# A change to a kernel

A Trainium2 kernel in raw Bass for eight cores. Each change is traced through the code before it is run; then its result is given, and at the end why.

## The inputs

From the reference program:

~~~python
kernel_name = 'mk_seq_preln_d1_jaxref_1024_e4e988'
~~~

The reference program's inputs, by name, type and shape, before any split over the cores:

~~~text
L0_attn_x: float32 [8, 2048, 1024]
L0_attn_Wq: float32 [1024, 1024]
L0_attn_bq: float32 [1024]
L0_attn_Wk: float32 [1024, 1024]
L0_attn_bk: float32 [1024]
L0_attn_Wv: float32 [1024, 1024]
L0_attn_bv: float32 [1024]
L0_attn_Wo: float32 [1024, 1024]
L0_attn_bo: float32 [1024]
L0_attn_g1: float32 [1024]
L0_attn_be1: float32 [1024]
L0_attn_W1: float32 [1024, 4096]
L0_attn_b1: float32 [4096]
L0_attn_W2: float32 [4096, 1024]
L0_attn_b2: float32 [1024]
L0_attn_g2: float32 [1024]
L0_attn_be2: float32 [1024]
L0_ffn_fast_b: float32 [16, 16]
L0_ffn_w_fc: float32 [4096, 1024]
L0_ffn_w_proj: float32 [1024, 4096]
L0_ffn_u: float32 [4096, 16]
L0_ffn_v: float32 [16, 1024]
L0_ffn_gate: float32 []
~~~

## The kernel

This version passes the check below. Parts that the changes do not touch are left out, as marked.

~~~python
import contextlib
import numpy as np
import concourse.bass as bass
import concourse.mybir as mybir
from concourse.bass_utils import run_bass_kernel_spmd
F32 = mybir.dt.float32
BF16 = mybir.dt.bfloat16
AF = mybir.ActivationFunctionType
ALU = mybir.AluOpType
AX = mybir.AxisListType
S, D, FF, NH, HD = 2048, 1024, 4096, 16, 64
ND, NF, NT = D // 128, FF // 128, S // 128
# ... lines 13 to 17 left out
NR = 4
# ... lines 19 to 29 left out
def slab_turn(n):
    return sum(1 for m in range(n + 1) if slab_buf(m) == slab_buf(n))
def out_index(n):
    return sum(1 for sl in SLABS[:n] if sl[0] != "wq")
STAGES = []
for _kind, _g in [("W1", 0), ("W2", 0), ("W1", 1), ("W2", 1), ("FC", 0), ("PJ", 0),
                  ("W1", 2), ("W2", 2), ("FC", 1), ("PJ", 1), ("W1", 3), ("W2", 3),
                  ("FC", 2), ("PJ", 2), ("FC", 3), ("PJ", 3)]:
    if _kind in ("W1", "FC"):
        STAGES.append((_kind, _g, 0, NF))
    else:
        for _h in range(2):
            STAGES.append((_kind, _g, _h, 16 if _kind == "W2" else 8))
RING0 = [sum(st[3] for st in STAGES[:k]) for k in range(len(STAGES) + 1)]
MAIN0 = [NF * sum(1 for st in STAGES[:k] if st[0] in ("W1", "FC")) for k in range(len(STAGES) + 1)]
HALF0 = [4 * sum(1 for st in STAGES[:k] if st[0] in ("W2", "PJ")) for k in range(len(STAGES) + 1)]
def stage_of(kind, g, h=0):
    return next(k for k, st in enumerate(STAGES) if st[:3] == (kind, g, h))
# ... lines 48 to 53 stand in the diff
    def __init__(self, eng, sem):
        self.eng, self.sem, self.n = eng, sem, 0
    def after(self, ins):
        ins.then_inc(self.sem, 1)
        self.n += 1
        self.eng.wait_ge(self.sem, self.n)
    def mark(self, ins):
        ins.then_inc(self.sem, 1)
# ... lines 62 to 65 left out
def build_program():
    nc = bass.Bass("TRN2", target_bir_lowering=False)
    def ext(name, shape):
        return nc.dram_tensor(name, shape, F32, kind="ExternalInput").ap()
    x_d = ext("x", [S, D])
    wq_d, wk_d, wv_d, wo_d = (ext(n, [D, D]) for n in ("wq", "wk", "wv", "wo"))
    w1t_d = ext("w1t", [NF, 128, ND, 128])
# ... lines 73 to 75 left out
    u_d = ext("u", [FF, 16])
    vw_d = ext("vw", [16, D])
    fbt_d = ext("fbt", [16, 16])
    gate_d = ext("gate", [1, 1])
    ident_d = ext("ident_in", [128, 128])
    b1_d = ext("b1c", [128, NF])
    bias_d = {nm: ext(nm, [D]) for nm in ("bq", "bk", "bv", "bo", "b2", "g1", "be1", "g2", "be2")}
    y_d = nc.dram_tensor("y", [S, D], F32, kind="ExternalOutput").ap()
# ... lines 84 to 90 stand in the diff
    def row(nm):
        return bias_d[nm].unsqueeze(0).partition_broadcast(128)
    with contextlib.ExitStack() as ctx:
        en = ctx.enter_context
        def sem(name):
            return en(nc.semaphore(name))
        T_t = en(nc.sbuf_tensor("T", [128, 16384], F32))
        H_t = en(nc.sbuf_tensor("H", [128, 16384], F32))
        R_t = en(nc.sbuf_tensor("R", [128, 19456], F32))
        ident = en(nc.sbuf_tensor("ident", [128, 128], F32))
        ident_b = en(nc.sbuf_tensor("ident_b", [128, 128], BF16))
        zeros_b = en(nc.sbuf_tensor("zeros_b", [128, 128], BF16))
        b1c = en(nc.sbuf_tensor("b1c_s", [128, NF], F32))
        vfb = en(nc.sbuf_tensor("vfb", [128, ND * 32], BF16))
# ... lines 105 to 125 left out
        def bankb(b):
            return psb[:, b * 1024:(b + 1) * 1024]
        def R(o, n=1024):
            return R_t[:, o:o + n]
# ... lines 130 to 135 left out
        PST = [R(8192), R(9216), R(10240), R(11264)]
        WST = [R(8192), R(9216)]
        WOUT = [Rb(10240), Rb(11264)]
        XS, Kb, Vb, Eb, BK, BV = R(12288), R(14336), R(15360), R(16384), R(17408), R(18432)
        ZHL = Rb(13312)
        QHL = [Rb(13312), Rb(18432)]
        Qb, BQ, KVT = R(12288), R(17408), R(14336)
        PJST = [R(15360, 512), R(15872, 512)]
        Wo = H_t[:, 0:8192]
        M_h, M_l = Hb[:, 16384:24576], Hb[:, 24576:32768]
        XO = [R(14336), R(12288)]
        PO = [R(16384), R(17408)]
        QN = R(9216)
        BO, G1, BE1 = (H_t[:, 4096 + 1024 * j:5120 + 1024 * j] for j in range(3))
# ... lines 150 to 156 stand in the diff
        PJ2 = [R(12288), R(18432)]
        PH0 = [R(8192 + 512 * t, 512) for t in range(4)]
        PH1 = [R(10240 + 512 * t, 512) for t in range(4)]
        ZH = [Rb(8192 + 512 * t, 512) for t in range(4)]
        ZL = [Rb(10240 + 512 * t, 512) for t in range(4)]
        X2 = [R(12288), R(18432)]
        ZT = R(13312)
        PIECE = [R(14336, 512), R(14848, 512), R(16384, 512)]
        TMP = [R(15360, 512), R(15872, 512)]
        RTMP = R(16896, 512)
# ... lines 167 to 186 left out
        q_hi, q_lo, bq_in, bq_ok = sem("q_hi"), sem("q_lo"), sem("bq_in"), sem("bq_ok")
# ... lines 188 to 190 left out
        o_mm, p_ev, a_var, a_rs, a_ok, a_hi, a_lo = (
            sem("o_mm"), sem("p_ev"), sem("a_var"), sem("a_rs"), sem("a_ok"), sem("a_hi"),
            sem("a_lo"))
        a_out = [sem("a_out0"), sem("a_out1")]
        ring_in = [sem(f"ring_in{j}") for j in range(NR)]
        pe_step, tmp_ok, hp, half_ev = sem("pe_step"), sem("tmp_ok"), sem("hp"), sem("half_ev")
        frow_in, u_in, scr_out, scr_in, spj_ok = (sem("frow_in"), sem("u_in"), sem("scr_out"),
                                                  sem("scr_in"), sem("spj_ok"))
        fs_in, fc_abs, fc_tern, fc_tr, fc_ot = ([sem("fs_in0"), sem("fs_in1")], sem("fc_abs"),
                                                sem("fc_tern"), sem("fc_tr"), sem("fc_ot"))
        fcs_out = [sem("fcs_out0"), sem("fcs_out1")]
        pj_in, pj_tern, pj_tr, pj_ot = ([sem("pj_in0"), sem("pj_in1")], sem("pj_tern"),
                                        sem("pj_tr"), sem("pj_ot"))
        pjs_out = [sem("pjs_out0"), sem("pjs_out1")]
        us_ok, u_tr, u_ev, ut_out = sem("us_ok"), sem("u_tr"), sem("u_ev"), sem("ut_out")
        pc_in = [sem(f"pc_in{j}") for j in range(3)]
        y_out = [sem(f"y_out{j}") for j in range(3)]
        l_x_in, x1_out = [sem("l_x_in0"), sem("l_x_in1")], [sem("x1_out0"), sem("x1_out1")]
        l_xb, l_v1, l_rs1, l_x1, l_v2, l_rs2, l_z, l_zh, l_zl = (
            sem("l_xb"), sem("l_v1"), sem("l_rs1"), sem("l_x1"), sem("l_v2"), sem("l_rs2"),
            sem("l_z"), sem("l_zh"), sem("l_zl"))
        t2_mm, t2_ok, y_tile = sem("t2_mm"), sem("t2_ok"), sem("y_tile")
        dve_own, act_own, pool_own = sem("dve_own"), sem("act_own"), sem("pool_own")
        def wait_tile(eng, j):
            eng.wait_ge(td[j % 2], sum(16 if m < NT else 32 for m in range(2 - j % 2, j + 1, 2)))
# ... lines 216 to 232 left out
        def prog_sync(sy):
            def load_x(s):
                sy.dma_start(out=XS, in_=x_d[s * 128:(s + 1) * 128, :]).then_inc(x_in, 16)
            def load_slab(n):
                kind, i, _ = SLABS[n]
                if kind == "w1":
                    src = w1t_d[i].rearrange("p k f -> p (k f)")
                elif kind == "wq":
                    src = wq_d[i * 128:(i + 1) * 128, :]
                else:
                    src = w2_d[i * 128:(i + 1) * 128, :]
# ... lines 244 to 317 left out
            for s in range(NT):
# ... lines 319 to 322 left out
                if s == 12:
                    sy.wait_ge(m_mm, 2 * ND)
                    for nm, dst in (("bo", BO), ("g1", G1), ("be1", BE1)):
                        sy.dma_start(out=dst, in_=row(nm)).then_inc(orow_in, 16)
# ... lines 327 to 333 left out
            def load_ring(n):
                kind, h, i = ring_src[n]
                b = n % NR
                if kind == "W1":
                    src, dst = w1s_d[i], RINGb[b]
                elif kind == "W2":
                    src, dst = w2s_d[h, i].rearrange("p a l c -> p (a l c)"), RINGb[b]
# ... lines 341 to 347 stand in the diff
            sy.dma_start(out=BE2, in_=row("be2")).then_inc(frow_in, 16)
            sy.dma_start(out=B2, in_=row("b2")).then_inc(frow_in, 16)
            for s in range(NT):
                slabs_of(2 * NT + s)
                if s + 2 < NT:
                    sy.wait_ge(p_ev, 2 * (s + 1))
# ... lines 354 to 363 left out
                if s == 12:
                    for b in range(2):
                        sy.wait_ge(wo_out[b], 16 * (NF // 2))
                    for n in range(NR):
                        load_ring(n)
            def load_fc(i):
                if i >= 2:
                    sy.wait_ge(fc_tern, i - 1)
                sy.dma_start(out=FST[i % 2], in_=wfc_d[i * 128:(i + 1) * 128, :]
                             ).then_inc(fs_in[i % 2], 16)
            def store_fc(i):
                sy.wait_ge(fc_ot, i + 1)
                sy.dma_start(out=fcs_d[i, :, 0:1024], in_=OUTT[i % 2]).then_inc(fcs_out[i % 2], 16)
            def load_pj(m):
                if m >= 2:
                    sy.wait_ge(pj_tern, m - 1)
                j, q = m // 4, m % 4
                sy.dma_start(out=PJ2[m % 2],
                             in_=wpj_d[j * 128:(j + 1) * 128, q * 1024:(q + 1) * 1024]
                             ).then_inc(pj_in[m % 2], 16)
# ... lines 384 to 397 stand in the diff
                    if n + NR < RING0[-1]:
                        nk = ring_src[n + NR][0]
                        if nk == "W2" and n + NR == RING0[1]:
                            wait_all_slabs(sy)
                        if nk == "FC" and n + NR == RING0[stage_of("FC", 0)]:
                            for b in range(2):
                                sy.wait_ge(fcs_out[b], 16 * NF // 2)
# ... lines 405 to 435 stand in the diff
                        wait_tile(sy, j - 2)
                        sy.wait_ge(l_zl, lt + 1)
                        for l, z in enumerate((ZH[lt % 4], ZL[lt % 4])):
# ... lines 439 to 446 stand in the diff
                            sy.dma_start(out=fcs_d[4 * qd:4 * qd + 4, :, 1024:1152]
                                         .transpose([1, 0, 2]),
                                         in_=UT.rearrange("p (i c) -> p i c", i=4)
                                         ).then_inc(ut_out, 16)
        def prog_pe(t):
            def transposes(j, src, b_hi=4, b_lo=5):
                hi, lo = src
                if j:
                    t.wait_ge(te_hi, j)
                for c in range(ND):
                    ins = t.transpose(bankb(b_hi)[:, c * 128:(c + 1) * 128],
                                      hi[:, c * 128:(c + 1) * 128], ident_b[:])
                ins.then_inc(tr_hi, 1)
                if j:
                    t.wait_ge(te_lo, j)
                for c in range(ND):
                    ins = t.transpose(bankb(b_lo)[:, c * 128:(c + 1) * 128],
                                      lo[:, c * 128:(c + 1) * 128], ident_b[:])
                ins.then_inc(tr_lo, 1)
            def both(buf):
                return buf[:, 0:1024], buf[:, 1024:2048]
            def project(s, b, j, wh, wl):
                ts = slice(s * 128, (s + 1) * 128)
                cols = slice(j * 512, (j + 1) * 512)
                for pi, (l, w) in enumerate(((0, wh), (1, wh), (0, wl))):
                    for k in range(ND):
                        ins = t.matmul(bank(b), T4[:, l, k, ts], wslab(w, k)[:, cols],
# ... lines 474 to 476 left out
            def kv_product(s):
                t.wait_ge(kq_n, s + 1)
                t.wait_ge(v_ev, 2 * (s + 1))
                for p in range(ND):
                    ins = t.matmul(bank(6 + p // 4)[:, (p % 4) * 128:(p % 4 + 1) * 128],
                                   Vb[:, p * 128:(p + 1) * 128], Kb[:, p * 128:(p + 1) * 128],
                                   start=False, stop=(s == NT - 1), skip_group_check=True)
                ins.then_inc(kv_mm, 1)
            def project_first(b, wh, wl, m0, done):
                for k in range(ND):
                    t.wait_ge(pw_split, m0 + k + 1)
                    for j in range(2):
                        cols = slice(j * 512, (j + 1) * 512)
                        for pi, (l, w) in enumerate(((0, wh), (1, wh), (0, wl))):
                            ins = t.matmul(bank(b + j), T4[:, l, k, 0:128], wslab(w, k)[:, cols],
                                           start=(pi == 0 and k == 0),
                                           stop=(pi == 2 and k == ND - 1))
                        if k == ND - 1:
                            ins.then_inc(done, 1)
# ... lines 496 to 499 left out
            for s in range(NT):
# ... lines 501 to 519 left out
                if s == 0:
                    t.wait_ge(par_in, 16 * 4)
                    for c in range(ND):
                        ins = t.matmul(bank(6)[:, c * 16:(c + 1) * 16],
                                       Eb[0:16, c * 128:(c + 1) * 128], fbt[:],
                                       start=True, stop=True)
                    ins.then_inc(vfb_mm, 1)
# ... lines 527 to 532 left out
            for s in range(NT):
# ... lines 534 to 541 left out
                if s >= 2:
                    t.wait_ge(q_hi, s - 1)
                    t.wait_ge(q_lo, s - 1)
# ... lines 545 to 557 left out
            for s in range(NT):
                t.wait_ge(te_hi, s + 2)
                t.wait_ge(te_lo, s + 2)
                for j in range(2):
                    if s < 2:
                        t.wait_ge(kq_ev, 2 * NT + 2 * (NT - 2 + s) + j + 1)
                    else:
                        t.wait_ge(p_ev, 2 * (s - 2) + j + 1)
                    project(s, 2 * (s % 2) + j, j, M_h, M_l).then_inc(o_mm, 1)
                if s < 2:
                    t.wait_ge(q_hi, NT - 2 + s + 1)
                    t.wait_ge(q_lo, NT - 2 + s + 1)
# ... lines 570 to 573 left out
            for k, (kind, g, h, ns) in enumerate(STAGES):
                base, other = 4 * (k % 2), 4 * ((k + 1) % 2)
                gcols = slice(g * GS, (g + 1) * GS)
                if k == len(STAGES) - 1:
                    ns -= NR
                for i in range(ns):
                    n = RING0[k] + i
                    slot = RINGb[n % NR]
                    if kind in ("W1", "FC"):
                        w = MAIN0[k] + i
                        b = base + i % 3
                        if i >= 3:
                            t.wait_ge(tmp_ok, w - 2)
                        elif k == 0:
                            t.wait_ge(p_ev, 2 * (NT - 2) + i + 1)
                        else:
# ... lines 590 to 597 stand in the diff
                                t.wait_ge(te_lo, NT + 1 + 4 * g + 4)
                            else:
                                wait_z1(t, g)
                        t.wait_ge(ring_in[n % NR], 16 * (n // NR + 1))
                        if kind == "W1":
                            for pi, (wl, l) in enumerate(((0, 0), (0, 1), (1, 0))):
                                for c in range(ND):
                                    o = wl * 1024 + c * 128
                                    ins = t.matmul(bank(b), slot[:, o:o + 128],
# ... lines 607 to 609 left out
                        else:
                            for l in range(2):
                                for c in range(ND):
                                    t.matmul(bank(b), slot[:, c * 128:(c + 1) * 128],
                                             T4[:, l, c, gcols], start=(l == 0 and c == 0),
                                             stop=False)
                            ins = t.matmul(bank(b), slot[0:96, 1024:1152], T2[0:96, :],
                                           start=False, stop=True)
                        ins.then_inc(pe_step, 1)
                    else:
                        t.wait_ge(ring_in[n % NR], 16 * (n // NR + 1))
                        per = 2 if kind == "W2" else 4
                        for e in range(per):
                            hi_i = i * per + e
                            if h == 0:
                                t.wait_ge(hp, MAIN0[k - 1] + hi_i + 1)
                            for tt in range(4):
                                if hi_i == 0:
                                    if h == 1:
# ... lines 629 to 643 stand in the diff
                                tk = slice(tt * 128, (tt + 1) * 128)
                                st_, sp_ = hi_i == 0, hi_i == NF - 1
                                hh, hl = h_pair(hi_i, 0)[:, tk], h_pair(hi_i, 1)[:, tk]
                                if kind == "W2":
                                    wh = slot[:, e * 1024:e * 1024 + 512]
                                    wl = slot[:, e * 1024 + 512:e * 1024 + 1024]
                                    t.matmul(bank(b), hh, wh, start=st_, stop=False)
# ... lines 651 to 657 stand in the diff
                    if k == 0 and i in (2, 4):
                        s = NT - 2 + i // 2 - 1
# ... lines 660 to 693 stand in the diff
                        if qd:
                            t.wait_ge(u_ev, qd)
                        else:
                            t.wait_ge(half_ev, HALF0[1] + 4)
                        for ii in range(4):
                            ins = t.transpose(bankb(7)[0:96, ii * 128:(ii + 1) * 128],
                                              UST[:, ii * 96:(ii + 1) * 96], ident_b[:])
                        ins.then_inc(u_tr, 1)
                    if k in T2_STAGE and i == t2_slot(kind):
                        zg = T2_STAGE[k]
                        t.wait_ge(half_ev, HALF0[k - 1] + 1)
                        wait_z1(t, zg)
                        zc = slice(zg * GS, (zg + 1) * GS)
                        for l in range(2):
                            for c in range(ND):
                                ins = t.matmul(bank(other)[0:32, :], vfb[:, c * 32:(c + 1) * 32],
                                               T4[:, l, c, zc], start=(l == 0 and c == 0),
                                               stop=(l == 1 and c == ND - 1))
                        ins.then_inc(t2_mm, 1)
            n0 = RING0[-1] - NR
            for n in range(n0, n0 + NR):
                t.wait_ge(ring_in[n % NR], 16 * (n // NR + 1))
            for tt in range(4):
# ... lines 717 to 723 stand in the diff
                                   stop=(hi_i == NF - 1))
                ins.then_inc(y_tile, 1)
        def prog_act(a):
            st = Steps(a, act_own)
            def t_lo(j, s, b=5):
                a.wait_ge(tr_lo, j + 1)
                a.copy(T4[:, 1, :, s * 128:(s + 1) * 128],
                       bankb(b).rearrange("p (c t) -> p c t", c=ND)).then_inc(te_lo, 1)
            def z_affine(s):
# ... lines 733 to 738 left out
                elif s:
                    wait_tile(a, s - 1)
                a.copy(ZHL[:, 0:1024], XS).then_inc(z_hi, 1)
            def p_hi(m):
                a.wait_ge(pw_in[m % 4], 16 * (m // 4 + 1))
                w = wv_h if m < ND else wk_h
                a.copy(wslab(w, m % ND), PST[m % 4]).then_inc(pw_hi, 1)
            def slab_hi(n):
                kind, i, _ = SLABS[n]
                a.wait_ge(ws_in[slab_buf(n)], 16 * slab_turn(n))
                if kind == "wq":
                    dst = wslab(wq_h, i)
                else:
# ... lines 752 to 755 left out
                    dst = WOUT[o % 2][:, 0:1024]
                a.copy(dst, WST[slab_buf(n)]).then_inc(ws_hi, 1)
# ... lines 758 to 773 left out
            a.copy(ident_b[:], ident[:]).then_inc(idb_ok, 1)
# ... lines 775 to 804 left out
            for s in range(NT):
# ... lines 806 to 830 left out
                a.copy(QHL[s % 2][:, 0:1024], QN).then_inc(q_hi, 1)
                pj_abs(4 * s + 2)
                pj_abs(4 * s + 3)
            for s in range(NT):
                slabs_of(2 * NT + s)
                t_lo(NT + 1 + s - 2, (s - 2) % NT)
                a.wait_ge(a_ok, s + 1)
                a.wait_ge(tr_lo, NT + s)
                a.copy(QHL[s % 2][:, 0:1024], PO[s % 2]).then_inc(a_hi, 1)
            def fc_scale(i):
                a.wait_ge(fs_in[i % 2], 16 * (i // 2 + 1))
                if i == 0:
                    a.wait_ge(a_out[0], 16 * (NT // 2))
                else:
                    a.wait_ge(fc_tern, i)
                for c in range(2):
                    if c:
                        a.wait_ge(fc_abs, 2 * i + 1)
                    a.activation(RTMP, FST[i % 2][:, c * 512:(c + 1) * 512], AF.Abs,
                                 accum_out=fsum[:, c:c + 1]).then_inc(fc_abs, 1)
            def fc_out(i):
                a.wait_ge(fc_tr, i + 1)
                if i >= 2:
# ... lines 854 to 872 stand in the diff
                        src = bank(base + i % 3)
                        a.wait_ge(pe_step, RING0[k] + i + 1)
                        if kind == "W1":
                            if w >= 2:
                                a.wait_ge(hp, w - 1)
                            a.activation(TMP[w % 2], src, AF.Gelu, bias=b1c[:, i:i + 1]
                                         ).then_inc(tmp_ok, 1)
                        else:
                            a.wait_ge(tmp_ok, w)
# ... lines 882 to 902 stand in the diff
                        if qd:
                            a.wait_ge(ut_out, 16 * qd)
                        a.copy(UT[0:96, :], bankb(7)[0:96, 0:512]).then_inc(u_ev, 1)
                    if k in LN_STAGE and i % 8 == 5:
                        lt = 4 * LN_STAGE[k] + i // 8
                        a.wait_ge(l_z, lt + 1)
                        a.copy(ZH[i // 8], ZT).then_inc(l_zh, 1)
        def prog_dve(v):
            st = Steps(v, dve_own)
            def t_hi(j, s, b=4):
                v.wait_ge(tr_hi, j + 1)
                v.tensor_copy(T4[:, 0, :, s * 128:(s + 1) * 128],
                              bankb(b).rearrange("p (c t) -> p c t", c=ND)).then_inc(te_hi, 1)
# ... lines 916 to 926 left out
            def p_lo(m):
                v.wait_ge(pw_hi, m + 1)
                wh, wl = (wv_h, wv_l) if m < ND else (wk_h, wk_l)
# ... lines 930 to 1011 left out
            for s in range(NT):
# ... lines 1013 to 1023 left out
                if s == 2:
                    v.wait_ge(kvt_ok, 1)
                    for p in range(ND):
                        src = bank(6 + p // 4)[:, (p % 4) * 128:(p % 4 + 1) * 128]
# ... lines 1028 to 1045 left out
                if s:
                    v.wait_ge(q_lo, s)
# ... lines 1048 to 1061 left out
            for s in range(NT):
# ... lines 1063 to 1067 left out
                for j in range(2):
                    cols = slice(j * 512, (j + 1) * 512)
                    v.wait_ge(o_mm, 2 * s + j + 1)
                    v.scalar_tensor_tensor(P[:, cols], bank(2 * (s % 2) + j), nmr0[:, s:s + 1],
                                           XO[s % 2][:, cols], ALU.add, ALU.add
                                           ).then_inc(p_ev, 1)
                    v.wait_ge(p_ev, 2 * s + j + 1)
# ... lines 1075 to 1095 left out
            def ternary(w, sc, dst, done):
                st.after(v.tensor_scalar(nthr, sc, -0.5, None, ALU.mult))
                st.after(v.tensor_scalar(GT, w, 2.0, sc, ALU.mult, ALU.is_gt))
                v.scalar_tensor_tensor(dst, w, nthr, GT, ALU.is_lt, ALU.subtract).then_inc(done, 1)
            def fc_ternary(i):
                v.wait_ge(fc_abs, 2 * (i + 1))
                sc = sc_fc[:, i:i + 1]
                st.after(v.tensor_tensor(fadd, fsum[:, 0:1], fsum[:, 1:2], ALU.add))
                st.after(v.tensor_scalar(sc, fadd, INV_D, 1e-5, ALU.mult, ALU.max))
                if i >= 2:
                    v.wait_ge(fc_tr, i - 1)
                elif i == 0:
                    wait_all_slabs(v)
                    v.wait_ge(a_out[1], 16 * (NT // 2))
                ternary(FST[i % 2], sc, TERN[i % 2], fc_tern)
            def pj_ternary(m):
                v.wait_ge(pj_in[m % 2], 16 * (m // 2 + 1))
                if m:
# ... lines 1114 to 1121 stand in the diff
                q = HALF0[k] + t
                dst = (PH0 if h == 0 else PH1)[t]
                v.wait_ge(pe_step, RING0[k] + ns)
                v.wait_ge(pc_in[q % 3], 16 * (q // 3 + 1))
                if g:
                    wait_tile(v, NT + 4 * (g - 1) + t)
                v.tensor_tensor(dst, bank(4 * (k % 2) + t), PIECE[q % 3], ALU.add
                                ).then_inc(half_ev, 1)
                v.wait_ge(half_ev, q + 1)
                st.after(v.tensor_tensor(dst, dst, B2[:, h * 512:(h + 1) * 512], ALU.add))
                return v.bn_stats(bnh[:, 6 * t:6 * t + 6] if h == 0 else bn6[:, 6:12], dst)
            def pj_half(k, t):
                kind, g, h, ns = STAGES[k]
                q = HALF0[k] + t
                if k == len(STAGES) - 1:
                    v.wait_ge(y_tile, t + 1)
                else:
                    v.wait_ge(pe_step, RING0[k] + ns)
# ... lines 1140 to 1143 left out
                v.tensor_tensor(PIECE[q % 3], tmp, PIECE[q % 3], ALU.add).then_inc(half_ev, 1)
            def ln_step(k, i):
                g, t, part = LN_STAGE[k], i // 8, i % 8
                lt = 4 * g + t
# ... lines 1148 to 1159 left out
                elif part == 2:
                    v.wait_ge(l_rs1, lt + 1)
                    v.wait_ge(l_xb, lt + 1)
# ... lines 1163 to 1166 left out
                    v.wait_ge(l_x1, 2 * lt + 2)
# ... lines 1168 to 1171 left out
                elif part == 4:
                    v.wait_ge(l_rs2, lt + 1)
                    if lt:
                        v.wait_ge(l_zh, lt)
                    v.tensor_scalar(ZT, X, mv2[:, 0:1], rs, ALU.subtract, ALU.mult
                                    ).then_inc(l_z, 1)
                elif part == 6:
                    v.wait_ge(l_zh, lt + 1)
                    v.wait_ge(l_z, lt + 1)
                    v.tensor_tensor(ZL[t], ZT, ZH[t], ALU.subtract).then_inc(l_zl, 1)
            def u_stack(qd):
                UF3 = UF.rearrange("p (i r) -> p i r", r=16)
                if qd == 0:
                    v.wait_ge(u_in, 16)
# ... lines 1186 to 1188 left out
                    st.after(v.tensor_tensor(UF3, UF3,
                                             gs_fc.unsqueeze(2).broadcast_to([128, NF, 16]),
                                             ALU.mult))
                else:
                    v.wait_ge(u_tr, qd)
# ... lines 1194 to 1201 left out
            for k, (kind, g, h, ns) in enumerate(STAGES):
                other = 4 * ((k + 1) % 2)
                if kind in ("W2", "PJ") and h == 1:
                    for tt in range(4):
                        if kind == "W2":
                            st.after(w2_half(k - 1, tt))
                        else:
                            if tt == 0 and k == stage_of("PJ", 0, 1):
# ... lines 1210 to 1228 stand in the diff
                        if k == 3 and i % 4 == 1:
                            u_stack(i // 4)
                    if k in T2_STAGE and i == t2_slot(kind):
                        v.wait_ge(t2_mm, T2_STAGE[k] + 1)
                        st.after(v.tensor_copy(T2[0:32, :], bank(other)[0:32, :]))
# ... lines 1234 to 1236 left out
                    if kind in ("W1", "FC"):
                        w = MAIN0[k] + i
                        v.wait_ge(tmp_ok, w + 1)
# ... lines 1240 to 1242 left out
            for tt in range(4):
                pj_half(len(STAGES) - 1, tt)
        def prog_pool(gp):
            st = Steps(gp, pool_own)
            gp.wait_ge(consts, 1)
            def rstd_z(s):
                gp.wait_ge(z_var, s + 1)
                st.after(gp.tensor_tensor(rstd0[:, s:s + 1], veps, half_pow[:, 0:1], ALU.pow))
# ... lines 1251 to 1256 left out
            for s in range(NT):
                gp.wait_ge(a_var, s + 1)
                gp.tensor_tensor(rs, veps, half_pow[:, 0:1], ALU.pow).then_inc(a_rs, 1)
                gp.wait_ge(a_ok, s + 1)
                gp.dma_start(out=a_d[s * 128:(s + 1) * 128, :], in_=PO[s % 2]
                             ).then_inc(a_out[s % 2], 16)
            def load_piece(q):
                kind, g, h, t = PIECES[q]
                if q >= 3:
                    if PIECES[q - 3][0] == "W2":
                        gp.wait_ge(half_ev, q - 2)
                    else:
                        gp.wait_ge(y_out[q % 3], 16 * y_stores_before(q, q % 3))
                lt = 4 * g + t
                rows = slice(lt * 128, (lt + 1) * 128)
                if kind == "W2":
                    src = a_d
                else:
                    src = x1_d
                    gp.wait_ge(x1_out[lt % 2], 16 * (lt // 2 + 1))
                gp.dma_start(out=PIECE[q % 3], in_=src[rows, h * 512:(h + 1) * 512]
                             ).then_inc(pc_in[q % 3], 16)
            def store_y(q):
                kind, g, h, t = PIECES[q]
                lt = 4 * g + t
                gp.wait_ge(half_ev, q + 1)
                gp.dma_start(out=y_d[lt * 128:(lt + 1) * 128, h * 512:(h + 1) * 512],
                             in_=PIECE[q % 3]).then_inc(y_out[q % 3], 16)
            def load_x2(lt):
                if lt >= 2:
                    gp.wait_ge(x1_out[lt % 2], 16 * (lt // 2))
                    gp.wait_ge(l_z, lt - 1)
                gp.dma_start(out=X2[lt % 2], in_=x_d[lt * 128:(lt + 1) * 128, :]
                             ).then_inc(l_x_in[lt % 2], 16)
            def ln_tile(lt):
                gp.wait_ge(l_x_in[lt % 2], 16 * (lt // 2 + 1))
                gp.tensor_tensor(X2[lt % 2], X2[lt % 2], BE2, ALU.add).then_inc(l_xb, 1)
                gp.wait_ge(l_v1, lt + 1)
                gp.tensor_tensor(rs, veps, half_pow[:, 0:1], ALU.pow).then_inc(l_rs1, 1)
                gp.wait_ge(l_x1, 2 * lt + 2)
                gp.dma_start(out=x1_d[lt * 128:(lt + 1) * 128, :], in_=X2[lt % 2]
                             ).then_inc(x1_out[lt % 2], 16)
                gp.wait_ge(l_v2, lt + 1)
                gp.tensor_tensor(rs, veps, half_pow[:, 0:1], ALU.pow).then_inc(l_rs2, 1)
            for b in range(2):
                gp.wait_ge(a_out[b], 16 * (NT // 2))
            gp.wait_ge(frow_in, 48)
            for q in range(3):
                load_piece(q)
            NP = len(PIECES)
            for k, (kind, g, h, ns) in enumerate(STAGES):
                if kind == "W2" and h == 1:
                    for t in range(4):
# ... lines 1310 to 1322 stand in the diff
                        ln_tile(lt)
                if kind == "PJ" and h == 1:
                    for t in range(4):
                        q = HALF0[k - 1] + t
                        store_y(q)
                        if t:
                            load_piece(q + 2)
                if k in YEV_STAGE:
                    for t in range(4):
                        q = HALF0[k - 1] + t
# ... lines 1333 to 1335 left out
                    q = HALF0[k - 1] + 3
                    if q + 3 < NP:
                        load_piece(q + 3)
            for t in range(4):
                q = HALF0[len(STAGES) - 1] + t
# ... lines 1341 to 1343 left out
            for b in range(3):
                gp.wait_ge(y_out[b], 16 * y_stores_before(NP, b))
# ... lines 1346 to 1379 left out
~~~

## The check

Each version is built for the chip and then run in the instruction-level simulator with its race detector on. The run must end, and the outputs must be finite and agree with the reference within bounds. A version can fail by a data race, a semaphore race, a deadlock, NaN or inf, wrong values, a read of memory that it has not written, or a refusal by the build. The simulator fills memory that was never written with NaN and refuses most reads of bytes that still belong to an earlier tile.

## Change 1, to the kernel above

~~~diff
--- before.py
+++ after.py
@@ -48,6 +48,16 @@
 LN_STAGE = {stage_of("W2", g, 1) + 1: g for g in range(G)}
 T2_STAGE = {k + 2: g for k, g in LN_STAGE.items()}
 YEV_STAGE = {stage_of("PJ", g, 1) + 1: g for g in range(G)}
+def fc_slab(k, i):
+    n = RING0[k] + i
+    return n // 2 if k <= 2 and n % 2 == 0 else None
+PJ_STAGE = stage_of("W2", 1, 0)
+def pj_slab(k, i):
+    return 16 * (k - PJ_STAGE) + i if k in (PJ_STAGE, PJ_STAGE + 1) else None
+def fc_bank(m):
+    return (6, 2, 4)[0 if m < 16 else 1 if m < 24 else 2] + m % 2
+def pj_bank(m):
+    return (6 if m < 16 else 2) + m % 2
 def t2_slot(kind):
     return 6 if kind == "W2" else 3
 class Steps:
@@ -84,7 +94,7 @@
     w1s_d = nc.dram_tensor("w1s", [NF, 128, 2048], BF16).ap()
     w2s_d = nc.dram_tensor("w2s", [2, NF // 2, 128, 2, 2, 512], BF16).ap()
     fcs_d = nc.dram_tensor("fcs", [NF, 128, 1152], BF16).ap()
-    pjs_d = nc.dram_tensor("pjs", [2, NF // 4, 128, 4, 512], BF16).ap()
+    pjs_d = nc.dram_tensor("pjs", [2, NF // 4, 128, 4, 4, 128], BF16).ap()
     a_d = nc.dram_tensor("a_res", [S, D], F32).ap()
     x1_d = nc.dram_tensor("x1_res", [S, D], F32).ap()
     scr_d = nc.dram_tensor("sc_row", [D], F32).ap()
@@ -150,7 +160,7 @@
         RINGb = [Rb(1024 * j) for j in range(NR)]
         G2, BE2, B2, SCROW = R(4096), R(5120), R(6144), R(7168)
         UF, UT, UST = R(16896, 512), Rb(17920, 256), Rb(17664, 192)
-        FST = [R(8192), R(9216)]
+        FST = [R(12288), R(18432)]
         TERN = [Rb(10240, 512), Rb(10752, 512)]
         OUTT = [Rb(11264, 512), Rb(11776, 512)]
         GT = Rb(17664, 512)
@@ -341,7 +351,7 @@
                 elif kind == "FC":
                     src, dst = fcs_d[i], RINGb[b][:, 0:1152]
                 else:
-                    src, dst = pjs_d[h, i].rearrange("p a c -> p (a c)"), RINGb[b]
+                    src, dst = pjs_d[h, i].rearrange("p j a c -> p (j a c)"), RINGb[b]
                 sy.dma_start(out=dst, in_=src).then_inc(ring_in[b], 16)
             sy.wait_ge(kq_mm, 4 * NT)
             sy.dma_start(out=G2, in_=row("g2")).then_inc(frow_in, 16)
@@ -384,14 +394,11 @@
             def store_pj(m):
                 sy.wait_ge(pj_ot, m + 1)
                 j, q = m // 4, m % 4
-                for e in range(2):
-                    sy.dma_start(out=pjs_d[j // 4, 2 * q + e, :, :,
-                                           (j % 4) * 128:(j % 4 + 1) * 128],
-                                 in_=OUTT[m % 2][:, e * 512:(e + 1) * 512]
-                                 .rearrange("p (a c) -> p a c", a=4)).then_inc(pjs_out[m % 2], 16)
+                sy.dma_start(out=pjs_d[j // 4, 2 * q:2 * q + 2, :, j % 4].transpose([1, 0, 2, 3]),
+                             in_=OUTT[m % 2].rearrange("p (e a c) -> p e a c", e=2, a=4)
+                             ).then_inc(pjs_out[m % 2], 16)
+            sy.wait_ge(p_ev, 2 * NT)
             load_fc(0)
-            sy.wait_ge(q_lo, NT)
-            load_fc(1)
             for k, (kind, g, h, ns) in enumerate(STAGES):
                 for i in range(ns):
                     n = RING0[k] + i
@@ -405,31 +412,40 @@
                             sy.wait_ge(ut_out, 16 * 8)
                         if nk == "PJ" and n + NR == RING0[stage_of("PJ", 0)]:
                             for b in range(2):
-                                sy.wait_ge(pjs_out[b], 32 * 16)
+                                sy.wait_ge(pjs_out[b], 16 * 16)
                         sy.wait_ge(pe_step, n + 1)
                         load_ring(n + NR)
-                    if k == 0:
-                        if i + 2 < NF:
-                            load_fc(i + 2)
-                        if i == 10:
-                            sy.wait_ge(p_ev, 2 * NT)
+                    m = fc_slab(k, i)
+                    if m is not None:
+                        if m == 2:
                             sy.wait_ge(tr_lo, 2 * NT + 1)
+                            load_fc(1)
+                            load_fc(2)
+                            load_fc(3)
+                        elif 2 < m and m + 1 < NF:
+                            load_fc(m + 1)
+                        if m:
+                            store_fc(m - 1)
+                    if k == 2 and i == 15:
+                        store_fc(NF - 1)
+                        sy.wait_ge(fc_abs, 2 * NF)
+                        sy.dma_start(out=UF.rearrange("p (i r) -> p i r", r=16),
+                                     in_=u_d.rearrange("(i p) r -> i p r", p=128)
+                                     .transpose([1, 0, 2])).then_inc(u_in, 16)
+                    m = pj_slab(k, i)
+                    if m is not None:
+                        if m == 0:
+                            sy.wait_ge(l_z, 4)
+                            for b in range(2):
+                                sy.wait_ge(x1_out[b], 16 * 2)
                             load_pj(0)
                             load_pj(1)
-                        if i:
-                            store_fc(i - 1)
-                    if k in (1, 2):
-                        m = i if k == 1 else 16 + i
-                        if m == 0:
-                            store_fc(NF - 1)
-                            sy.wait_ge(fc_abs, 2 * NF)
-                            sy.dma_start(out=UF.rearrange("p (i r) -> p i r", r=16),
-                                         in_=u_d.rearrange("(i p) r -> i p r", p=128)
-                                         .transpose([1, 0, 2])).then_inc(u_in, 16)
                         if m + 2 < 32:
                             load_pj(m + 2)
                         if m:
                             store_pj(m - 1)
+                    if k == PJ_STAGE + 2 and i == 0:
+                        store_pj(31)
                     if k in LN_STAGE and i % 8 == 7:
                         lt = 4 * LN_STAGE[k] + i // 8
                         j = NT + lt
@@ -439,8 +455,6 @@
                             sy.dma_start(out=T4[:, l, :, lt * 128:(lt + 1) * 128], in_=z,
                                          transpose=True).then_inc(td[j % 2], 16)
                     if k == 3:
-                        if i == 0:
-                            store_pj(31)
                         if i % 4 == 3:
                             qd = i // 4
                             sy.wait_ge(u_ev, qd + 1)
@@ -590,8 +604,10 @@
                             t.wait_ge(half_ev, HALF0[k - 2] + i + 1)
                             if k - 1 in T2_STAGE:
                                 t.wait_ge(t2_ok, T2_STAGE[k - 1] + 1)
-                            if k == 3 and i < 2:
-                                t.wait_ge(pj_ot, 31 + (1 if i else 0))
+                            if k == 3:
+                                t.wait_ge(fc_ot, NF)
+                            if k == PJ_STAGE + 2:
+                                t.wait_ge(pj_ot, 32)
                         if i == 0:
                             if kind == "W1":
                                 t.wait_ge(te_hi, NT + 1 + 4 * g + 4)
@@ -629,15 +645,15 @@
                                         if tt == 0:
                                             t.wait_ge(tmp_ok, MAIN0[k])
                                         if tt == 2 and k == 2:
+                                            t.wait_ge(fc_ot, 24)
+                                        if tt == 2 and k == PJ_STAGE + 1:
                                             t.wait_ge(pj_ot, 16)
-                                        if tt == 3 and k == 5:
-                                            t.wait_ge(u_ev, 8)
                                     elif k == 1:
                                         if tt == 0:
                                             t.wait_ge(te_hi, 2 * NT + 1)
                                             t.wait_ge(te_lo, 2 * NT + 1)
                                         if tt == 2:
-                                            t.wait_ge(fc_ot, NF)
+                                            t.wait_ge(fc_ot, 16)
                                     elif k >= 3:
                                         t.wait_ge(half_ev, HALF0[k - 2] + tt + 1)
                                 b = base + tt
@@ -651,7 +667,7 @@
                                     t.matmul(bank(b), hl, wh, start=False, stop=False)
                                     ins = t.matmul(bank(b), hh, wl, start=False, stop=sp_)
                                 else:
-                                    wh = slot[:, e * 512:(e + 1) * 512]
+                                    wh = slot.rearrange("p (j a c) -> p a j c", j=4, a=4)[:, e]
                                     t.matmul(bank(b), hh, wh, start=st_, stop=False)
                                     ins = t.matmul(bank(b), hl, wh, start=False, stop=sp_)
                         ins.then_inc(pe_step, 1)
@@ -660,34 +676,36 @@
                         t.wait_ge(a_hi, s + 1)
                         t.wait_ge(a_lo, s + 1)
                         transposes(NT + 1 + s, both(QHL[s % 2]))
-                    if k == 0:
-                        for m in ([i - 1] if i < NF - 1 else [i - 1, i]):
-                            if m >= 0:
-                                t.wait_ge(fc_tern, m + 1)
-                                if m >= 2:
-                                    t.wait_ge(fc_ot, m - 1)
-                                for c in range(ND):
-                                    ins = t.transpose(bankb(6 + m % 2)[:, c * 128:(c + 1) * 128],
-                                                      TERN[m % 2][:, c * 128:(c + 1) * 128],
-                                                      ident_b[:])
-                                ins.then_inc(fc_tr, 1)
-                    if k in (1, 2):
-                        m0 = i if k == 1 else 16 + i
-                        for m in ([m0 - 1] if i < 15 else [m0 - 1, m0]):
-                            if m >= 0 and not (k == 2 and i == 0):
-                                b = (2 if k == 1 else 4) + m % 2
-                                t.wait_ge(pj_tern, m + 1)
-                                if m >= 2:
-                                    t.wait_ge(pj_ot, m - 1)
-                                if m in (0, 1):
-                                    t.wait_ge(tmp_ok, MAIN0[1])
-                                if m in (16, 17):
-                                    t.wait_ge(half_ev, m % 2 + 1)
-                                for c in range(ND):
-                                    ins = t.transpose(bankb(b)[:, c * 128:(c + 1) * 128],
-                                                      TERN[m % 2][:, c * 128:(c + 1) * 128],
-                                                      ident_b[:])
-                                ins.then_inc(pj_tr, 1)
+                    m = fc_slab(k, i - 1) if i else None
+                    if m is not None:
+                        t.wait_ge(fc_tern, m + 1)
+                        if m >= 2:
+                            t.wait_ge(fc_ot, m - 1)
+                        if m == 16:
+                            t.wait_ge(tmp_ok, MAIN0[1])
+                        if m == 24:
+                            t.wait_ge(half_ev, 2)
+                        for c in range(ND):
+                            ins = t.transpose(bankb(fc_bank(m))[:, c * 128:(c + 1) * 128],
+                                              TERN[m % 2][:, c * 128:(c + 1) * 128],
+                                              ident_b[:])
+                        ins.then_inc(fc_tr, 1)
+                    m0 = pj_slab(k, i)
+                    if m0 is not None:
+                        for m in [m0 - 1] * (i > 0) + [m0] * (i == 15):
+                            t.wait_ge(pj_tern, m + 1)
+                            if m >= 2:
+                                t.wait_ge(pj_ot, m - 1)
+                            if m == 0:
+                                t.wait_ge(tmp_ok, MAIN0[PJ_STAGE])
+                                t.wait_ge(u_ev, 8)
+                            if m == 16:
+                                t.wait_ge(half_ev, HALF0[PJ_STAGE] + 4)
+                            for c in range(ND):
+                                ins = t.transpose(bankb(pj_bank(m))[:, c * 128:(c + 1) * 128],
+                                                  TERN[m % 2][:, c * 128:(c + 1) * 128],
+                                                  ident_b[:])
+                            ins.then_inc(pj_tr, 1)
                     if k == 3 and i % 4 == 2:
                         qd = i // 4
                         t.wait_ge(us_ok, qd + 1)
@@ -717,7 +735,8 @@
                 tk = slice(tt * 128, (tt + 1) * 128)
                 for i in range(4 * NR):
                     hi_i = NF - 4 * NR + i
-                    wh = RINGb[(n0 + i // 4) % NR][:, (i % 4) * 512:(i % 4 + 1) * 512]
+                    wh = RINGb[(n0 + i // 4) % NR].rearrange("p (j a c) -> p a j c", j=4,
+                                                             a=4)[:, i % 4]
                     b = 4 * ((len(STAGES) - 1) % 2) + tt
                     t.matmul(bank(b), h_pair(hi_i, 0)[:, tk], wh, start=False, stop=False)
                     ins = t.matmul(bank(b), h_pair(hi_i, 1)[:, tk], wh, start=False,
@@ -854,19 +873,17 @@
                     a.wait_ge(fcs_out[i % 2], 16 * (i // 2))
                 else:
                     wait_all_slabs(a)
-                a.copy(OUTT[i % 2], bankb(6 + i % 2)).then_inc(fc_ot, 1)
+                a.copy(OUTT[i % 2], bankb(fc_bank(i))).then_inc(fc_ot, 1)
             def pj_out(m):
                 a.wait_ge(pj_tr, m + 1)
                 if m >= 2:
-                    a.wait_ge(pjs_out[m % 2], 32 * (m // 2))
+                    a.wait_ge(pjs_out[m % 2], 16 * (m // 2))
                 else:
                     a.wait_ge(fcs_out[m % 2], 16 * NF // 2)
-                a.copy(OUTT[m % 2], bankb((2 if m < 16 else 4) + m % 2)).then_inc(pj_ot, 1)
+                a.copy(OUTT[m % 2], bankb(pj_bank(m))).then_inc(pj_ot, 1)
             a.preload_act_table_set("gelu_and_others")
             for k, (kind, g, h, ns) in enumerate(STAGES):
                 base, other = 4 * (k % 2), 4 * ((k + 1) % 2)
-                if k == 0:
-                    fc_scale(0)
                 for i in range(ns):
                     if kind in ("W1", "FC"):
                         w = MAIN0[k] + i
@@ -882,21 +899,17 @@
                             st.after(a.activation(RTMP, src, AF.Relu, scale=scn_fc[:, i:i + 1]))
                             a.wait_ge(hp, w - 1)
                             a.activation(TMP[w % 2], RTMP, AF.Square).then_inc(tmp_ok, 1)
-                    if k == 0:
-                        if i + 1 < NF:
-                            fc_scale(i + 1)
-                        if i:
-                            fc_out(i - 1)
-                        if i in (2, 4):
-                            s = NT - 2 + i // 2 - 1
-                            t_lo(NT + 1 + s, s)
-                        if i == NF - 1:
-                            fc_out(i)
-                    if k in (1, 2):
-                        m0 = i if k == 1 else 16 + i
-                        for m in ([m0 - 1] if i < 15 else [m0 - 1, m0]):
-                            if m >= 0 and not (k == 2 and i == 0):
-                                pj_out(m)
+                    if k == 0 and i in (2, 4):
+                        s = NT - 2 + i // 2 - 1
+                        t_lo(NT + 1 + s, s)
+                    if fc_slab(k, i) is not None:
+                        fc_scale(fc_slab(k, i))
+                    elif i and fc_slab(k, i - 1) is not None:
+                        fc_out(fc_slab(k, i - 1))
+                    m0 = pj_slab(k, i)
+                    if m0 is not None:
+                        for m in [m0 - 1] * (i > 0) + [m0] * (i == 15):
+                            pj_out(m)
                     if k == 3 and i % 4 == 2:
                         qd = i // 4
                         a.wait_ge(u_tr, qd + 1)
@@ -1114,8 +1127,11 @@
                     v.wait_ge(pj_tern, m)
                 if m >= 2:
                     v.wait_ge(pj_tr, m - 1)
-                else:
-                    v.wait_ge(fc_tr, NF)
+                elif m == 0:
+                    wait_tile(v, NT + 2)
+                    wait_tile(v, NT + 3)
+                    v.wait_ge(u_tr, 8)
+                    v.wait_ge(ut_out, 16 * 8)
                 ternary(PJ2[m % 2], sc_pj[:, m // 4:m // 4 + 1], TERN[m % 2], pj_tern)
             def w2_half(k, t):
                 kind, g, h, ns = STAGES[k]
@@ -1210,19 +1226,22 @@
                                 v.wait_ge(scr_in, 16)
                             pj_half(k - 1, tt)
                 for i in range(ns):
-                    if k == 0:
-                        fc_ternary(i)
-                        if i in (2, 4):
-                            s = NT - 2 + i // 2 - 1
-                            t_hi(NT + 1 + s, s)
-                    if k in (1, 2):
-                        pj_ternary(i if k == 1 else 16 + i)
+                    if k == 0 and i in (2, 4):
+                        s = NT - 2 + i // 2 - 1
+                        t_hi(NT + 1 + s, s)
+                    if fc_slab(k, i) is not None:
+                        fc_ternary(fc_slab(k, i))
+                    if pj_slab(k, i) is not None:
+                        pj_ternary(pj_slab(k, i))
                     if k in YEV_STAGE and i in (0, 2, 4, 6):
                         pj_half(k - 1, i // 2)
                     if k in LN_STAGE:
                         if k == 3 and i == 0:
                             for b in range(2):
-                                v.wait_ge(pjs_out[b], 32 * 16)
+                                v.wait_ge(fcs_out[b], 16 * NF // 2)
+                        if k == PJ_STAGE + 2 and i == 0:
+                            for b in range(2):
+                                v.wait_ge(pjs_out[b], 16 * 16)
                         ln_step(k, i)
                         if k == 3 and i == 0:
                             v.memset(UT[96:128, :], 0.0)
@@ -1310,13 +1329,16 @@
                         q = HALF0[k - 1] + t
                         load_piece(q + 3)
                 if k == 3:
-                    gp.wait_ge(pj_tern, 32)
+                    gp.wait_ge(fc_tern, NF)
                     load_x2(0)
                     load_x2(1)
+                if k == PJ_STAGE + 2:
+                    gp.wait_ge(pj_tern, 32)
+                    load_x2(4)
                 if k in LN_STAGE:
                     for t in range(4):
                         lt = 4 * LN_STAGE[k] + t
-                        if lt >= 1 and lt + 1 < NT and lt + 1 >= 2:
+                        if lt >= 1 and lt + 1 < NT and lt + 1 != 4:
                             load_x2(lt + 1)
                         q = HALF0[k - 1] + t
                         load_piece(q + 3)
~~~

### Trace

1. The hunks in order.
 - New helpers: `fc_slab`, `pj_slab`, `PJ_STAGE`, `fc_bank`, `pj_bank`.
 - `pjs_d` gets shape [2, 8, 128, 4, 4, 128].
 - `FST` moves to R(12288) and R(18432).
 - `load_ring` uses the new PJ view.
 - `store_pj` becomes one DMA, so the `pjs_out` counts halve.
 - Sync prologue: `load_fc(0)` now follows `p_ev` 2*NT, and `load_fc(1)` leaves the prologue.
 - Sync stage loop: new placing of `load_fc`, `store_fc`, the UF load, `load_pj` and `store_pj`.
 - PE: new waits on `fc_ot`, `pj_ot` and `u_ev`, a new `wh` view, and new trips for the FC and PJ transposes.
 - ACT: new trips for `fc_scale`, `fc_out` and `pj_out`.
 - DVE: new trips for `fc_ternary` and `pj_ternary`, and other waits.
 - Pool: `load_x2(0)`, `load_x2(1)` and `load_x2(4)` are gated differently.

2. Stage numbers. `STAGES` gives k0 W1 g0 (32 trips), k1 and k2 W2 g0 (16 each), k3 W1 g1 (32), k4 and k5 W2 g1 (16 each), k6 FC 0. `RING0` is 0, 32, 48, 64, 96, 112, 128. `PJ_STAGE` is 4.
 `fc_slab` is `n // 2` for even n with k <= 2, so k0 holds slabs 0..15 at i = 0, 2, ..., 30, k1 holds 16..23 and k2 holds 24..31. `pj_slab` gives 0..15 in k4 and 16..31 in k5. All 32 slabs of each kind are covered once.

3. PSUM banks. k0 uses banks 0..2 while FC slabs use 6 and 7. k1 uses 4..7, and PE holds tt=2 with `t.wait_ge(fc_ot, 16)`.
 FC slabs 16..23 use banks 2 and 3, guarded by `tmp_ok` MAIN0[1]. In k2 `fc_ot` 24 guards banks 2 and 3, and slabs 24..31 use banks 4 and 5 after `half_ev` 2. k3 writes banks 4..6 after `fc_ot` NF.
 PJ slabs use 6 and 7 in k4, after `tmp_ok` 64 and `u_ev` 8, and 2 and 3 in k5, after `half_ev` 12. k5 waits for `pj_ot` 16 and k6 for `pj_ot` 32. The bank handovers are ordered.

4. The pjs layout. The store writes `[j // 4, 2q:2q+2, :, j % 4]` transposed to p, e, a, c, matching `OUTT` split as e=2, a=4, c=128. The ring slot holds (j a c), and the matmul reads `"p (j a c) -> p a j c"` at e, giving [128, 4, 128], 512 columns with a contiguous 128-element inner run. The order is the same 512 columns as before. One store per slab gives 16 stores of 16 on each `pjs_out`, which agrees with `16 * 16`.

5. Does the new `FST` touch live data? FST[0] is XO[1], whose last printed read signals `p_ev`, and `load_fc(0)` follows `p_ev` 32. FST[1] is R(18432), the same columns as QHL[1] = Rb(18432). Its last readers are the PE transposes of attention tile s = 15, so the load needs their completion. That is what `sy.wait_ge(tr_lo, 2 * NT + 1)` = 33 provides. No race there, but the position of that wait needs a run by hand.

6. When does `tr_lo` reach 33? Each `transposes(j, ...)` adds 1. ACT's `t_lo(j, ...)` waits `tr_lo` j + 1, and the printed call `transposes(NT + 1 + s, both(QHL[s % 2]))` has j = 32 for s = 15.
 In k0 that call stands under `if k == 0 and i in (2, 4)` with `s = NT - 2 + i // 2 - 1`: i = 2 gives s = 14 and i = 4 gives s = 15. So count 33 comes from PE trip i = 4, after its trip i = 3.

7. When does sync issue `load_fc(1)`? It stands under `if m == 2`, which is n = 4, so trip i = 4. Before it on that trip come `sy.wait_ge(pe_step, n + 1)` = 5, a signal of PE trip 4, and then `tr_lo` 33. No other printed line issues `load_fc(1)`: the prologue call was removed, and the `elif` needs m > 2.

8. Does anything need slab 1 before PE trip 4? PE at i = 0: no FC transpose. At i = 1: `fc_slab(0, 0)` = 0, so it waits `fc_tern` 1, which can be met because FST[0] is loaded. At i = 2: matmul, then the tile-14 transposes, and `fc_slab(0, 1)` is None. At i = 3: `m = fc_slab(k, i - 1)` = `fc_slab(0, 2)` = 1, so PE executes `t.wait_ge(fc_tern, 2)`.

9. Follow that wait.
 - `fc_tern` 2 comes from DVE `fc_ternary(1)`, which waits `fc_abs` 4.
 - `fc_abs` 4 comes from ACT `fc_scale(1)` at i = 2, whose first line is `a.wait_ge(fs_in[1], 16)`.
 - `fs_in[1]` is raised only by loads of odd slabs, the first being `load_fc(1)`.
 - `load_fc(1)` is behind `pe_step` 5 and `tr_lo` 33 on sync.
 - Both of those come from PE trip 4, which lies behind PE's `fc_tern` 2 wait in trip 3.
 The cycle is PE, DVE, ACT, sync, PE.

10. Could an engine step past its blocked wait? These are waits in each engine's own instruction stream, and the Trainium skill's "Trainium Architecture — The Big Picture" page describes engines with separate program counters synchronising only through semaphores. PE cannot issue the later transposes while its stream stands at `fc_tern` 2; the LDWEIGHTS pull-ahead does not carry a transpose past a wait.
 In the old text `load_fc(1)` preceded the stage loop, and the `tr_lo` wait on sync guarded only the PJ loads at i = 10, so this loop of dependences is new.

11. Remaining places, briefly. GT overlaps UST and UT; `pj_ternary(0)` waits `u_tr` 8 and `ut_out` 128, so that closes. PJ2 shares columns with X2: sync waits `l_z` 4 and both `x1_out` 32 before `load_pj(0)`, and `load_x2(4)` waits `pj_tern` 32, then `load_x2(5)` follows behind it. TERN and OUTT share columns with ZL, closed by `wait_tile` NT+2 and NT+3 and by the `fcs_out` and `pjs_out` waits in the LN stages.

12. Weighing. The layouts, banks and buffer reuse hold where printed. The cycle of step 9 depends on no timing: it is met in the first trips of k0, before any output of the feed-forward part. The forecast is a hang, with PE at `fc_tern` 2, DVE at `fc_abs`, ACT at `fs_in[1]` and sync short of `load_fc(1)`.

Verdict before the run: it deadlocks (chance of passing: 3 in 100).

### Result

The version deadlocked.

~~~text
DeadlockException: Deadlock detected!
simulate(): machine quiescent with 5 timeline(s) still parked — deadlock:
  Core 0: SP waits for PE, PE waits for DVE, DVE waits for ACT, ACT waits for SP.
  Core 0: SP is stuck at I-576 (EventSemaphore, just before kernel.py:355): pe_step (Sem171) is 4 and must be >= 5. PE I-6056 (Matmult, kernel.py:622) would add 1, but comes 34 instructions after I-6022, where PE is stuck; 439 more instructions would add to it.
  Core 0: PE is stuck at I-6022 (EventSemaphore, just before kernel.py:689): fc_tern (Sem183) is 1 and must be >= 2. DVE I-21914 (TensorScalarPtr, kernel.py:1112) would add 1, but comes 9 instructions after I-21905, where DVE is stuck; 30 more instructions would add to it.
  Core 0: DVE is stuck at I-21905 (EventSemaphore, just before kernel.py:1116): fc_abs (Sem182) is 2 and must be >= 4. ACT I-19023 (Activation, kernel.py:868) would add 1, but comes 2 instructions after I-19021, where ACT is stuck; 61 more instructions would add to it.
  Core 0: ACT is stuck at I-19021 (EventSemaphore, just before kernel.py:868): fs_in1 (Sem181) is 0 and must be >= 16. SP I-579 (DMACopy, kernel.py:382) would add 16, but comes 3 instructions after I-576, where SP is stuck; 15 more instructions would add to it.
  Core 0: PL is stuck at I-24549 (EventSemaphore, just before kernel.py:1296): half_ev (Sem174) is 0 and must be >= 1. DVE I-22281 (TensorTensor, kernel.py:1144) would add 1, but comes 376 instructions after I-21905, where DVE is stuck; 63 more instructions would add to it.
~~~

## Trying a fix

Step 9 found this cycle. `pe_step` 4 of 5 is sync before `load_fc(1)`; `fc_tern` 1 of 2, `fc_abs` 2 of 4 and `fs_in1` 0 of 16 are PE, DVE and ACT. PE must take slab 1 after tile 15's transposes, whose columns FST[1] reuses.

~~~diff
--- before.py
+++ after.py
@@ -677,5 +677,8 @@
                         t.wait_ge(a_lo, s + 1)
                         transposes(NT + 1 + s, both(QHL[s % 2]))
-                    m = fc_slab(k, i - 1) if i else None
+                    if k == 0 and i in (3, 4):
+                        m = 1 if i == 4 else None
+                    else:
+                        m = fc_slab(k, i - 1) if i else None
                     if m is not None:
                         t.wait_ge(fc_tern, m + 1)
~~~

PE now reaches trip 4 with `tmp_ok` 2, `te_hi` 32 and `te_lo` 32 already due, gives `pe_step` 5 and `tr_lo` 33, and only then waits for `fc_tern` 2. ACT holds in `fc_out(1)` until `fc_tr` 2, and sync's `load_fc(3)` and `store_fc(1)` follow. Slab order and counts stay. The risk is a second fault in the unrun PJ slabs, the LN buffers or left-out lines. Chance of passing: 80 in 100.

The patched version passed the check.

The pass confirms that the deadlock is gone and that the later PJ slabs and LN buffers show no fault in the simulator; the patched version was not run on a chip. The patch cures the fault by one reordering on PE. It gives up slab 1's place in trip 3: ACT's `fc_out(1)` in trip 3 now waits for PE's trip 4. Taking tile 15's transposes and `load_fc(1)` in earlier trips is another place to mend, untested.

## Why change 1 failed

The deciding rule comes from the code: each stream stops at its own unmet wait, so a load must not wait for a PE trip that lies behind the use of its own data. In the kernel before the change `load_fc(1)` preceded the stage loop and waited for `q_lo`, not for a later PE trip. A chip would hang too, since by the Trainium skill the engines have separate streams and synchronise through semaphores; not run there.

The trace in hindsight. Steps 6 to 9 decided it, and step 10 rightly excludes PE passing its wait. The pass of the patched version leaves the bank handovers of step 3 and the pjs layout of step 4, both unchanged by the patch, without a fault in the simulator. The runs showed no second fault. Step 5's `XO[1]` reads rest partly on left-out lines, as "last printed read" says.

To carry over. When a buffer load is moved behind a new wait in a staged loop, find the instruction that satisfies that wait and check that nothing it needs, on its own engine or on another, waits for the loaded data. An earlier trip of another engine may wait for the data, as ACT's `fc_scale(1)` and DVE's `fc_ternary(1)` in trip 2 still do in the patched version, so long as PE's trip 4 reaches its transposes without them.
